# A change to a kernel

A Trainium2 kernel in raw Bass. Each change is traced through the code before it is run; then its result is given, and at the end why.

## The inputs

From the reference program:

~~~python
kernel_name = 'mk_gnn_resnorm_d4_gnn_r8_607a3d'
~~~

The reference program's inputs, by name, type and shape:

~~~text
x: float32 [6250, 128]
src: int32 [100000]
dst: int32 [100000]
edge_attr_10: float32 [100000, 10]
edge_attr_3: float32 [100000, 3]
edge_weight1: float32 [100000, 1]
L0_gnn_gate_w: float32 [266, 128]
L0_gnn_gate_b: float32 [128]
L0_gnn_cand_w: float32 [266, 128]
L0_gnn_cand_b: float32 [128]
L0_gnn_bn_gamma: float32 [128]
L0_gnn_bn_beta: float32 [128]
L1_gnn_w_in: float32 [128, 128]
L1_gnn_b_in: float32 [128]
L1_gnn_w_au: float32 [128, 8]
L1_gnn_b_au: float32 [8]
L1_gnn_w_av: float32 [128, 8]
L1_gnn_w1: float32 [128, 128]
L1_gnn_b1: float32 [128]
L1_gnn_w2: float32 [128, 128]
L1_gnn_b2: float32 [128]
L2_gnn_W0: float32 [128, 128]
L2_gnn_b0: float32 [128]
L2_gnn_W1: float32 [128, 128]
L2_gnn_b1: float32 [128]
L2_gnn_W2: float32 [128, 128]
L2_gnn_b2: float32 [128]
L3_gnn_Wq: float32 [128, 128]
L3_gnn_bq: float32 [128]
L3_gnn_Wk: float32 [128, 128]
L3_gnn_bk: float32 [128]
L3_gnn_Wv: float32 [128, 128]
L3_gnn_bv: float32 [128]
L3_gnn_We1: float32 [128, 1]
L3_gnn_be1: float32 [128]
L3_gnn_We2: float32 [8, 128]
L3_gnn_be2: float32 [8]
L3_gnn_Wo: float32 [128, 128]
L3_gnn_bo: float32 [128]
L3_gnn_ln_g: float32 [128]
L3_gnn_ln_b: float32 [128]
~~~

## The kernel

This version passes the check below. Parts that the changes do not touch are left out, as marked.

~~~python
from contextlib import ExitStack
import numpy as np
import concourse.bass as bass
# ... lines 4 to 9 stand in the diff
P = 128
N = 6250
E = 100000
D = 128
H = 8
HD = D // H
EF = 10
B = -(-N // P)
NP = B * P
LAST = N - (B - 1) * P
COLS = -(-E // P)
C = 4
LANES = 4
T = COLS + B
T = -(-T // (C * LANES)) * C * LANES
# ... lines 25 to 30 stand in the diff
SG = 17
NSG = COLS // SG
# ... lines 33 to 38 left out
    at = 0
# ... lines 40 to 49 left out
def over0(v):
    return not isinstance(v, int) or v > 0
# ... lines 52 to 59 stand in the diff
def bc_last(ap, n):
    return ap.unsqueeze(len(ap.shape)).to_broadcast([*ap.shape, n])
def chunk_loop(eng, body, peel=2):
    for it in range(peel):
# ... lines 64 to 66 left out
    for it in range(ITERS, ITERS + 2):
        body(it)
def at_stage(it, lane, lag):
    if isinstance(it, int):
        c = LANES * it + lane - lag
        return (c, c % LANES) if 0 <= c < NCH else None
    return it * LANES + (lane - lag), (lane - lag) % LANES
# ... lines 74 to 85 left out
def load_and_sort(nc, K, io, late, x):
    ctx = ExitStack()
    with ctx:
        sb, ps = ctx_tools(nc, ctx)
# ... lines 90 to 92 left out
        pos = {"s": sb("src_pos", [P, COLS]), "d": sb("dst_pos", [P, T])}
        pos_i = {"s": sb("src_pos_i", [P, COLS], I32), "d": late.pos}
        blk = sb("blk", [P, COLS])
        mask = sb("mask", [P, COLS])
# ... lines 97 to 102 stand in the diff
        tile_no = sb("tile_no", [P, G])
        past = sb("past", [P, G, B - 1])
        tb_f = sb("tb_f", [P, G])
        tb_i = {"s": sb("tb_s", [P, G], I32), "d": sb("tb_d", [P, G], I32)}
        pad = sb("pad", [P, 104, REC_S])
        pad_d = sb("pad_d", [P, 104, REC_D])
        stage_s = sb("stage_s", [P, 2, SG, REC_S])
        stage_i = sb("stage_i", [P, 2, SG], I32)
        p_cnt = {"s": ps("p_cnt_s", [P, 2, 64]), "d": ps("p_cnt_d", [P, 2, 64])}
        new = Sems(nc, K.used_sems, "sort")
        loaded, consts, chain, counted, summed = new("loaded", "consts", "chain", "counted", "summed")
# ... lines 114 to 120 stand in the diff
        def _(sp):
            sp.dma_start(key["s"][:], io["src"]).then_inc(loaded, 16)
            sp.dma_start(key["d"][:], io["dst"]).then_inc(loaded, 16)
            sp.dma_start(x[:].rearrange("p b d -> p (b d)"), io["x"]).then_inc(loaded, 16)
            sp.dma_start(feats[:].rearrange("p a b -> p (a b)"), io["ef"]).then_inc(loaded, 16)
# ... lines 126 to 133 stand in the diff
                rows = recs[k].rearrange("(a p n) w -> a p (n w)", p=P, n=104)
                for a in range(T // 104):
                    sp.dma_start(rows[a], src[:].rearrange("p n w -> p (n w)")).then_inc(pads_out, 16)
            for n, k in enumerate("sd"):
                sp.wait_ge(map_ready, n + 1)
                sp.dma_start(K.map_dram[k].rearrange("(p n) -> p n", p=P), tb_i[k][:]).then_inc(map_out, 16)
                sp.wait_ge(map_out, 16 * (n + 1))
                sp.dma_start(K.blocks[k][0:1, :], K.map_dram[k][0:T].unsqueeze(0)).then_inc(maps_in, 16)
# ... lines 142 to 157 stand in the diff
                for half in range(2):
                    pool.wait_ge(staged[half], 1 * (it + 1))
                    pool.sem_inc(gate, 1)
                    for j in range(SG):
                        pool.indirect_dma_start(
                            K.rec_s, bass.IndirectOffsetOnAxis(ap=stage_i[:, half, j:j + 1], axis=0),
                            stage_s[:, half, j, :], None,
                            bounds_check=T * P - 1, oob_is_err=False).then_inc(sent[half], 16)
# ... lines 166 to 168 left out
            for half in range(2):
                pool.wait_ge(sent[half], 16 * SG * (NSG // 2))
        @block.scalar
        def _(act):
            act.wait_ge(loaded, 16 * n_loads)
            act.wait_ge(pos_ready, 1)
            def fill(it):
                for half in range(2):
                    cols = bass.ds((it * 2 + half) * SG, SG)
                    if over0(it):
                        act.wait_ge(sent[half], 16 * SG * it)
# ... lines 180 to 182 left out
                    nc.scalar.activation(dst[:, :, 1], whole["d"][:, cols], ACT.Copy)
                    nc.scalar.activation(dst[:, :, 2:2 + EF], feats[:, cols, :], ACT.Copy)
                    nc.scalar.activation(dst[:, :, 2 + EF], length[:, cols], ACT.Copy).then_inc(staged[half], 1)
            fill(0)
            with act.Fori(1, NSG // 2) as it:
# ... lines 188 to 198 stand in the diff
            def link(ins):
                count[0] += 1
                ins.then_inc(chain, 1)
                dve.wait_ge(chain, count[0])
# ... lines 203 to 212 stand in the diff
                link(dve.tensor_scalar(key[k][:], key[k][:], 7, None, ALU.arith_shift_right))
                link(dve.tensor_copy(blk[:], key[k][:]))
                link(dve.scalar_tensor_tensor(out=local[k][:], in0=blk[:], scalar=-float(P), in1=whole[k][:],
                                              op0=ALU.mult, op1=ALU.add))
            for n, k in enumerate("sd"):
                if n == 1:
                    dve.wait_ge(summed, 1)
# ... lines 220 to 225 left out
                dve.wait_ge(summed, n + 1)
# ... lines 227 to 251 left out
def load_order(nc, K, k):
    ctx = ExitStack()
    with ctx:
        sb, ps = ctx_tools(nc, ctx)
        groups = [(g * P, min(P, T - g * P)) for g in range(-(-T // P))]
# ... lines 257 to 272 stand in the diff
        def _(pe):
            for n, (t0, nt) in enumerate(groups):
                pe.wait_ge(row_in[n % 2], 16 * (n // 2 + 1))
                if n >= 2:
                    pe.wait_ge(copied, n - 1)
                v = rows[0:nt, n % 2, 0:P * words].rearrange("t (e w) -> t w e", w=words)
                for i, w in enumerate([0, 1, REC_S - 1][:3 if k == "s" else 2]):
                    mm = pe.transpose(turned[:, n % 2, i, 0:nt], v[:, w, :], K.ident[0:nt, 0:nt])
                mm.then_inc(turned_in, 1)
        @block.vector
        def _(dve):
            for n, (t0, nt) in enumerate(groups):
                dve.wait_ge(turned_in, n + 1)
                dve.tensor_copy(K.key[k][:, t0:t0 + nt], turned[:, n % 2, 0, 0:nt])
                last = dve.tensor_copy(K.other[k][:, t0:t0 + nt], turned[:, n % 2, 1, 0:nt])
# ... lines 288 to 293 stand in the diff
        sb, ps = ctx_tools(nc, ctx)
        group = sb(f"{stage}_group", [P, G, D])
        turned = sb(f"{stage}_turned", [P, G, P])
        result = sb(f"{stage}_result", [P, G, max(o[1] for o in outs)])
        p_turn = ps(f"{stage}_p_turn", [P, 2, 4, P])
        p_out = ps(f"{stage}_p_out", [P, 4, 512])
        new = Sems(nc, K.used_sems, stage)
        picked, turns, turned_in, product, taken, stored = new(
# ... lines 302 to 305 left out
        block = ctx.enter_context(nc.Block())
# ... lines 307 to 310 left out
        def _(act):
            def body(it):
                if over0(it):
                    act.wait_ge(turns, it)
                nc.scalar.activation(group[:], nodes[:, bass.ds(it * G, G), :], ACT.Copy).then_inc(picked, 1)
                act.wait_ge(turns, it + 1)
                if over0(it):
                    act.wait_ge(product, it * n_out)
                nc.scalar.activation(turned[:, 0:4, :], p_turn[:, 0, :, :], ACT.Copy)
                nc.scalar.activation(turned[:, 4:G, :], p_turn[:, 1, 0:G - 4, :], ACT.Copy).then_inc(turned_in, 1)
            body(0)
            with act.Fori(1, NG) as it:
                body(it)
        @block.tensor
        def _(pe):
            def body(it):
                pe.wait_ge(picked, it + 1)
                if over0(it):
                    pe.wait_ge(turned_in, it)
                for i in range(G):
                    mm = pe.transpose(p_turn[:, i // 4, i % 4, :], group[:, i, :], K.ident[:])
                mm.then_inc(turns, 1)
                pe.wait_ge(turned_in, it + 1)
                for o, (w, n, _, _) in enumerate(outs):
                    if over0(it * n_out + o):
                        pe.wait_ge(taken, it * n_out + o)
                    for i in range(G):
                        mm = pe.matmul(product_of(n, i), turned[:, i, :], w, start=True, stop=True)
                    mm.then_inc(product, 1)
# ... lines 340 to 343 left out
        def _(pool):
            if clear is not None:
                pool.memset(clear[:], 0.0)
        @block.vector
        def _(dve):
            def body(it):
                for o, (_, n, bias, target) in enumerate(outs):
                    dve.wait_ge(product, it * n_out + o + 1)
                    if o in drams:
                        before = it * len(drams) + drams.index(o)
                        if over0(before):
                            dve.wait_ge(stored, before * 16)
                    per = 512 // n if n >= 128 else 4
                    for a in range(0, G, per):
# ... lines 358 to 360 left out
                        if bias is None:
                            last = dve.tensor_copy(dst, p)
                        else:
                            last = dve.tensor_tensor(dst, p, bc_mid(bias, m), ALU.add)
                    last.then_inc(taken, 1)
# ... lines 366 to 369 left out
        def _(sp):
            def body(it):
                for o in drams:
                    table, col, width = outs[o][3]
                    sp.wait_ge(taken, it * n_out + o + 1)
                    rows = table.rearrange("(b n) f -> n b f", n=P)
                    sp.dma_start(rows[:, bass.ds(it * G, G), col:col + width], result[:, :, 0:width]).then_inc(stored, 16)
            if drams:
                body(0)
                with sp.Fori(1, NG) as it:
                    body(it)
                sp.wait_ge(stored, 16 * NG * len(drams))
def on_vector(nc, K, stage, program):
    with ExitStack() as ctx:
        new = Sems(nc, K.used_sems, stage)
        chain, asked, answered = new("chain", "asked", "answered")
        block = ctx.enter_context(nc.Block())
        todo = []
        @block.vector
        def _(dve):
            count = [0]
            def link(ins):
                count[0] += 1
                ins.then_inc(chain, 1)
                dve.wait_ge(chain, count[0])
            def scalar_step(out, in_, func, **kw):
                todo.append((out, in_, func, kw))
                dve.sem_inc(asked, 1)
                dve.wait_ge(answered, len(todo))
            program(dve, link, scalar_step)
        @block.scalar
        def _(act):
            for n, (out, in_, func, kw) in enumerate(todo):
                act.wait_ge(asked, n + 1)
                nc.scalar.activation(out, in_, func, **kw).then_inc(answered, 1)
def layer_norm(dve, link, scalar_step, K, t, tmp, scale=None, shift=None):
# ... lines 406 to 418 left out
class Edges:
    def __init__(self, nc, K, k):
        self.nc, self.K, self.k = nc, K, k
    def pick_others(self, act, out, c):
        return self.nc.scalar.activation(out, self.K.other[self.k][:, bass.ds(c * C, C)], ACT.Copy)
# ... lines 424 to 429 stand in the diff
def edge_pass0(nc, K, own, agg, late):
    ctx = ExitStack()
    with ctx:
        sb, ps = ctx_tools(nc, ctx)
        ed = Edges(nc, K, "s")
        idx = sb("e0_idx", [P, LANES, C], I32)
# ... lines 436 to 458 stand in the diff
        block = ctx.enter_context(nc.Block())
        @block.gpsimd
        def _(pool):
            def body(it):
                for lane in range(LANES):
                    if (at := at_stage(it, lane, 0)) is not None:
# ... lines 465 to 475 left out
                        for i in range(C):
                            pool.indirect_dma_start(
                                K.rec_d, bass.IndirectOffsetOnAxis(ap=late_i[:, l % 2, i:i + 1], axis=0),
                                late_rec[:, l % 2, i, :], None,
                                bounds_check=T * P - 1, oob_is_err=False).then_inc(late_out[l % 2], 16)
            chunk_loop(pool, body)
            for half in range(2):
                pool.wait_ge(late_out[half], 16 * C * NCH // 2)
        @block.sync
        def _(sp):
            chunks = K.rec_s.rearrange("(c t e) w -> e c t w", t=C, e=P)
            def body(it):
                for lane in range(LANES):
# ... lines 489 to 495 stand in the diff
        @block.scalar
        def _(act):
            act.preload_act_table_set(EXP_LN_SET)
            def body(it):
                for lane in range(LANES):
                    if (at := at_stage(it, lane, 0)) is not None:
                        c, l = at
                        if over0(c - LANES + 1):
                            act.wait_ge(far_in[l], 64 * (lane_turn(it, lane, 0) - 1))
                        ed.pick_others(act, idx[:, l, :], c).then_inc(picked, 1)
                        if over0(c - 1):
                            act.wait_ge(late_out[l % 2], 16 * C * half_turns(it, lane))
                        nc.scalar.activation(late_i[:, l % 2, :], late.pos[:, bass.ds(c * C, C)], ACT.Copy)
                        nc.scalar.activation(late_rec[:, l % 2], late.rec[:, bass.ds(c * C, C), :], ACT.Copy
                                             ).then_inc(late_set, 1)
                    if (at := at_stage(it, lane, 2)) is not None:
                        c, l = at
# ... lines 513 to 520 stand in the diff
                        nc.scalar.activation(low[:, l % 2], low[:, l % 2], ACT.Exp).then_inc(sig_done, 1)
                    if (at := at_stage(it, lane, 3)) is not None:
                        c, l = at
# ... lines 524 to 531 left out
        def _(pe):
            regs = [pe.alloc_register(f"e0_pe{i}") for i in range(C)]
            def body(it):
# ... lines 535 to 561 stand in the diff
                        for i in range(C):
                            mm = pe.matmul(p_agg[:, l % 2, i, :], S[:, l, i, :], low[:, l % 2, i, :],
                                           start=True, stop=True)
                        mm.then_inc(summed, 1)
            chunk_loop(pe, body)
# ... lines 567 to 579 stand in the diff
                        if over0(c - 1):
                            dve.wait_ge(summed, c - 1)
                        dve.scalar_tensor_tensor(out=low[:, l % 2], in0=z[:, l % 2, :, 0:D], scalar=0.0,
                                                 in1=soft[:, l % 2, :, 0:D], op0=ALU.min, op1=ALU.subtract)
# ... lines 584 to 586 left out
                    if (at := at_stage(it, lane, 3)) is not None:
                        c, l = at
                        dve.wait_ge(z_done, c + 1)
                        dve.wait_ge(far_in[l], 64 * lane_turn(it, lane, 3))
                        dve.tensor_tensor(z[:, l % 2], p_z[:, l % 2], far[:, l], ALU.add).then_inc(z_read, 1)
                    if (at := at_stage(it, lane, 4)) is not None:
                        c, l = at
                        dve.wait_ge(sig_done, c + 1)
                        dve.tensor_tensor(low[:, l % 2], low[:, l % 2], z[:, l % 2, :, D:2 * D], ALU.mult).then_inc(msg_done, 1)
# ... lines 596 to 599 left out
def lane_turn(it, lane, lag):
    return (LANES * it + lane - lag) // LANES + 1 if isinstance(it, int) else it + (lane - lag) // LANES + 1
def half_turns(it, lane):
    return (LANES * it + lane) // 2
def add_to_blocks(dve, ed, regs, c, agg, p, n, summed, added):
    blocks = ed.block_values(dve, regs, c)
    dve.wait_ge(summed, c + 1)
# ... lines 607 to 632 left out
def batch_norm(nc, K, agg, tmp):
    with ExitStack() as ctx:
        sb, ps = ctx_tools(nc, ctx)
        p_sum = ps("bn_p_sum", [P, 2, 512])
        mean, rstd = sb("bn_mean", [P, D]), sb("bn_rstd", [P, D])
        new = Sems(nc, K.used_sems, "bn")
        chain, mean_sum, squares, var_sum, asked, rooted = new("chain", "mean_sum", "squares", "var_sum", "asked", "rooted")
        block = ctx.enter_context(nc.Block())
        def column_sums(pe, bank, src, done):
            for b in range(B):
                rows = P if b < B - 1 else LAST
                mm = pe.matmul(p_sum[:, bank, 0:D], K.ones[0:rows, :], src[0:rows, b, :],
# ... lines 645 to 647 left out
        def _(pe):
            column_sums(pe, 0, agg, mean_sum)
            pe.wait_ge(squares, 1)
            column_sums(pe, 1, tmp, var_sum)
        @block.scalar
        def _(act):
            act.wait_ge(asked, 1)
            nc.scalar.activation(mean[:], rstd[:], ACT.Sqrt).then_inc(rooted, 1)
# ... lines 656 to 658 left out
            def link(ins):
                count[0] += 1
                ins.then_inc(chain, 1)
                dve.wait_ge(chain, count[0])
# ... lines 663 to 671 left out
def edge_pass1a(nc, K, peak):
    ctx = ExitStack()
    with ctx:
        sb, ps = ctx_tools(nc, ctx)
        ed = Edges(nc, K, "d")
        R = C * H
        idx = sb("m1_idx", [P, LANES, C], I32)
        far = sb("m1_far", [P, LANES, C, D + H])
        S = sb("m1_S", [P, 2, C, P])
        a_u = sb("m1_au", [P, 2, C, H])
        keys = sb("m1_keys", [P, 2, C, H])
        same = sb("m1_same", [R, 2, P + 1])
# ... lines 684 to 690 left out
        p_turn = ps("m1_p_turn", [R, 2, 2, 2 * P])
        p_back = ps("m1_p_back", [P, 2, 2, 4 * R * 2])
        p_max = ps("m1_p_max", [P, 2, C, 2 * P])
        new = Sems(nc, K.used_sems, "m1")
# ... lines 695 to 697 left out
        hot, laid, turned, scanned, scan_steps, returned, copied, spread, maxed = new(
            "hot", "laid", "turned", "scanned", "scan_steps", "returned", "copied", "spread", "maxed")
        cleared, cand_steps, pe_gate = new("cleared", "cand_steps", "pe_gate")
        block = ctx.enter_context(nc.Block())
# ... lines 702 to 718 left out
        def _(sp):
            chunks = K.spill1.rearrange("(c e t) w -> e c t w", t=C, e=P)
            def body(it):
                for lane in range(LANES):
                    if (at := at_stage(it, lane, 2)) is not None:
                        c, l = at
                        sp.wait_ge(far_in[l], 64 * lane_turn(it, lane, 2))
                        sp.dma_start(chunks[:, bass.ds(c, 1), :, :].rearrange("e c t w -> e c (t w)"),
                                     far[:, l:l + 1, :, :].rearrange("p o t w -> p o (t w)")).then_inc(spilled[l], 16)
            chunk_loop(sp, body)
            for l in range(LANES):
                sp.wait_ge(spilled[l], 16 * ITERS)
# ... lines 731 to 832 left out
def edge_pass1b(nc, K, own, agg):
    ctx = ExitStack()
    with ctx:
        sb, ps = ctx_tools(nc, ctx)
        ed = Edges(nc, K, "d")
        M = D + H + 1
        far = sb("a1_far", [P, LANES, C, D + H])
        S = sb("a1_S", [P, 4, C, P])
        ST = sb("a1_ST", [P, 2, C * P])
# ... lines 842 to 844 left out
        p_turn = ps("a1_p_turn", [P, C * P])
        p_own = ps("a1_p_own", [P, 2, C, P])
        p_agg = ps("a1_p_agg", [P, 2, C, 2 * P])
        new = Sems(nc, K.used_sems, "a1")
        far_in = new("far_in0", "far_in1", "far_in2", "far_in3")
        hot, turned, kept, owned, steps, exped, msg_done, summed, added, cleared = new(
            "hot", "turned", "kept", "owned", "steps", "exped", "msg_done", "summed", "added", "cleared")
        block = ctx.enter_context(nc.Block())
        @block.sync
        def _(sp):
            chunks = K.spill1.rearrange("(c e t) w -> e c t w", t=C, e=P)
            def body(it):
                for lane in range(LANES):
                    if (at := at_stage(it, lane, 0)) is not None:
                        c, l = at
                        if over0(c - LANES + 1):
                            sp.wait_ge(msg_done, c - LANES + 1)
                        sp.dma_start(far[:, l:l + 1, :, :].rearrange("p o t w -> p o (t w)"),
                                     chunks[:, bass.ds(c, 1), :, :].rearrange("e c t w -> e c (t w)")
                                     ).then_inc(far_in[l], 16)
            chunk_loop(sp, body)
# ... lines 866 to 961 left out
        sb, _ = ctx_tools(nc, ctx)
# ... lines 963 to 971 left out
                def _(sp):
                    rows = K.table1.rearrange("(b n) f -> n b f", n=P)
                    sp.dma_start(rows[:, :, 0:D], h[:]).then_inc(out, 16)
                    sp.wait_ge(out, 16)
# ... lines 976 to 1004 left out
    ctx = ExitStack()
    with ctx:
        sb, ps = ctx_tools(nc, ctx)
        ed = Edges(nc, K, "d")
# ... lines 1009 to 1011 left out
        S = sb(f"{s}_S", [P, 2, C, P])
        p_agg = ps(f"{s}_p_agg", [P, 2, C, D])
        new = Sems(nc, K.used_sems, s)
        picked, gate = new("picked", "gate")
        far_in = new("far_in0", "far_in1", "far_in2", "far_in3")
        hot, summed, added = new("hot", "summed", "added")
        block = ctx.enter_context(nc.Block())
# ... lines 1019 to 1034 left out
        def _(act):
            def body(it):
                for lane in range(LANES):
                    if (at := at_stage(it, lane, 0)) is not None:
                        c, l = at
                        if over0(c - LANES + 1):
                            act.wait_ge(far_in[l], 64 * (lane_turn(it, lane, 0) - 1))
                        ed.pick_others(act, idx[:, l, :], c).then_inc(picked, 1)
            chunk_loop(act, body)
# ... lines 1044 to 1059 left out
        def _(dve):
            regs = [dve.alloc_register(f"{s}_dve{i}") for i in range(C)]
            def body(it):
                for lane in range(LANES):
                    if (at := at_stage(it, lane, 1)) is not None:
                        c, l = at
                        if over0(c - 1):
                            dve.wait_ge(summed, c - 1)
                        ed.one_hot(dve, S[:, l % 2], c).then_inc(hot, 1)
                    if (at := at_stage(it, lane, 2)) is not None:
                        c, l = at
                        add_to_blocks(dve, ed, regs, c, agg, p_agg[:, l % 2], D, summed, added)
            chunk_loop(dve, body)
def layer2(nc, K, x, root):
    with ExitStack() as ctx:
        sb, _ = ctx_tools(nc, ctx)
# ... lines 1076 to 1085 left out
                def _(sp, i=i, out=out):
                    sp.dma_start(K.table2[i].rearrange("(b n) f -> n b f", n=P), agg[:]).then_inc(out, 16)
                    sp.wait_ge(out, 16)
# ... lines 1089 to 1099 left out
def edge_pass3a(nc, K, q, logit):
    ctx = ExitStack()
    with ctx:
        sb, ps = ctx_tools(nc, ctx)
        ed = Edges(nc, K, "s")
# ... lines 1105 to 1107 left out
        S = sb("l3_S", [P, 2, C, P])
        ST = sb("l3_ST", [P, 2, C * P])
        LT = sb("l3_LT", [C, 2, P])
# ... lines 1111 to 1114 left out
        p_turn = ps("l3_p_turn", [P, C * P])
# ... lines 1116 to 1119 left out
        new = Sems(nc, K.used_sems, "l3")
# ... lines 1121 to 1123 left out
        hot, turned, kept, q_done, hid_in, hid_out, biased, multiplied, steps = new(
            "hot", "turned", "kept", "q_done", "hid_in", "hid_out", "biased", "multiplied", "steps")
        block = ctx.enter_context(nc.Block())
# ... lines 1127 to 1143 left out
        def _(sp):
            chunks = K.spill3.rearrange("(c e t) w -> e c t w", t=C, e=P)
            def body(it):
                for lane in range(LANES):
                    if (at := at_stage(it, lane, 2)) is not None:
                        c, l = at
                        sp.wait_ge(far_in[l], 64 * lane_turn(it, lane, 2))
                        sp.dma_start(chunks[:, bass.ds(c, 1), :, :], far[:, l:l + 1, :, D:2 * D]).then_inc(spilled[l], 16)
            chunk_loop(sp, body)
            for l in range(LANES):
                sp.wait_ge(spilled[l], 16 * ITERS)
# ... lines 1155 to 1247 left out
        sb, ps = ctx_tools(nc, ctx)
        cut, turn, real = sb("cut", [P, T]), sb("turn", [P, T]), sb("real", [P, T])
        most, row, diag = sb("most", [P, H]), sb("row", [H, 1]), sb("diag", [H, H])
        every = sb("every", [P, H])
        p_row, p_all = ps("p_row", [H, P]), ps("p_all", [P, H])
        new = Sems(nc, K.used_sems, "cut")
        chain, turned, asked, answered, ready, crossed = new("chain", "turned", "asked", "answered", "ready", "crossed")
        block = ctx.enter_context(nc.Block())
# ... lines 1256 to 1258 left out
            def link(ins):
                count[0] += 1
                ins.then_inc(chain, 1)
                dve.wait_ge(chain, count[0])
# ... lines 1263 to 1292 left out
        def _(pe):
            pe.wait_ge(ready, 1)
            pe.transpose(p_row[:], most[:], K.ident[:]).then_inc(crossed, 1)
            pe.wait_ge(ready, 2)
            pe.matmul(p_all[:], K.ones[0:H, :], diag[:], start=True, stop=True).then_inc(crossed, 1)
        @block.scalar
        def _(act):
            act.wait_ge(asked, 1)
            nc.scalar.activation(cut[:], turn[:], ACT.Sin).then_inc(answered, 1)
            act.wait_ge(asked, 2)
            nc.scalar.activation(logit[:], logit[:], ACT.Exp).then_inc(answered, 1)
def edge_pass3b(nc, K, weight, agg):
    ctx = ExitStack()
    with ctx:
        sb, ps = ctx_tools(nc, ctx)
        ed = Edges(nc, K, "s")
        M = D + H
        far = sb("v3_far", [P, LANES, C, D])
        S = sb("v3_S", [P, 2, C, P])
        msg = sb("v3_msg", [P, 2, C, M])
        p_agg = ps("v3_p_agg", [P, 2, C, 2 * P])
        new = Sems(nc, K.used_sems, "v3")
        far_in = new("far_in0", "far_in1", "far_in2", "far_in3")
        hot, weights_in, msg_done, summed, added, cleared = new(
            "hot", "weights_in", "msg_done", "summed", "added", "cleared")
        block = ctx.enter_context(nc.Block())
        @block.sync
        def _(sp):
            chunks = K.spill3.rearrange("(c e t) w -> e c t w", t=C, e=P)
            def body(it):
                for lane in range(LANES):
                    if (at := at_stage(it, lane, 0)) is not None:
                        c, l = at
                        if over0(c - LANES + 1):
                            sp.wait_ge(msg_done, c - LANES + 1)
                        sp.dma_start(far[:, l:l + 1, :, :], chunks[:, bass.ds(c, 1), :, :]).then_inc(far_in[l], 16)
            chunk_loop(sp, body)
        @block.scalar
        def _(act):
            def body(it):
                for lane in range(LANES):
                    if (at := at_stage(it, lane, 2)) is not None:
                        c, l = at
                        if over0(c - 1):
                            act.wait_ge(summed, c - 1)
                        nc.scalar.activation(msg[:, l % 2, :, D:M], weight[:, bass.ds(c * C, C), :], ACT.Copy
                                             ).then_inc(weights_in, 1)
            chunk_loop(act, body)
        @block.tensor
        def _(pe):
            def body(it):
                for lane in range(LANES):
                    if (at := at_stage(it, lane, 2)) is not None:
# ... lines 1346 to 1350 left out
                        for i in range(C):
                            mm = pe.matmul(p_agg[:, l % 2, i, 0:M], S[:, l % 2, i, :], msg[:, l % 2, i, :],
# ... lines 1353 to 1356 left out
        def _(dve):
# ... lines 1358 to 1360 left out
            def body(it):
                for lane in range(LANES):
                    if (at := at_stage(it, lane, 2)) is not None:
# ... lines 1364 to 1369 left out
                        dve.wait_ge(far_in[l], 16 * lane_turn(it, lane, 2))
                        for i in range(C):
                            mm = dve.tensor_tensor(msg[:, h, i, 0:D].rearrange("p (h d) -> p h d", h=H),
                                                   far[:, l, i, :].rearrange("p (h d) -> p h d", h=H),
                                                   bc_last(msg[:, h, i, D:M], HD), ALU.mult)
                        mm.then_inc(msg_done, 1)
# ... lines 1376 to 1381 left out
        sb, _ = ctx_tools(nc, ctx)
# ... lines 1383 to 1406 left out
def layers(nc, top, K, io):
# ... lines 1408 to 1419 left out
    with nc.Block() as block:
        @block.sync
        def _(sp):
            sp.dma_start(io["out"], x[:].rearrange("p b d -> p (b d)")).then_inc(stored, 16)
            sp.wait_ge(stored, 16)
class Late:
    def __init__(self, nc, ctx):
        self.pos = ctx.enter_context(nc.sbuf_tensor("late_pos", [P, T], I32))
        self.rec = ctx.enter_context(nc.sbuf_tensor("late_rec", [P, T, REC_D], F32))
class Kept:
    def __init__(self, nc, ctx):
        def sb(name, shape, dt=F32):
# ... lines 1432 to 1442 stand in the diff
        self.length = sb("len_sorted", [P, T])
# ... lines 1444 to 1449 stand in the diff
        self.table2 = [nc.dram_tensor(f"table2_{i}", [NP, D], F32).ap() for i in range(3)]
        self.table3 = nc.dram_tensor("table3", [NP, 2 * D], F32).ap()
        self.spill1 = nc.dram_tensor("spill1", [T * P, D + H], F32).ap()
        self.spill3 = nc.dram_tensor("spill3", [T * P, D], F32).ap()
# ... lines 1454 to 1456 left out
    def v(self, name):
        a, b = V_COLS[name]
# ... lines 1459 to 1465 stand in the diff
        K = Kept(nc, ctx)
        layers(nc, ctx, K, io)
def lay_out(a):
    a = {k: np.asarray(v) for k, v in a.items()}
    def padded(v, rows, fill=0):
# ... lines 1471 to 1479 left out
    both = np.concatenate([gate, cand], 1)
# ... lines 1481 to 1490 left out
    zeros = np.zeros(H, np.float32)
    for name, v in (("b0", np.concatenate([a["L0_gnn_gate_b"], a["L0_gnn_cand_b"]])), ("b_in1", a["L1_gnn_b_in"]),
# ... lines 1493 to 1495 left out
                    ("b_kv3", np.concatenate([a["L3_gnn_bk"], a["L3_gnn_bv"]])), ("b_bias3", a["L3_gnn_be2"]),
                    ("b_o3", a["L3_gnn_bo"]), ("bn_g", a["L0_gnn_bn_gamma"]), ("bn_b", a["L0_gnn_bn_beta"]),
                    ("ln_g", a["L3_gnn_ln_g"]), ("ln_b", a["L3_gnn_ln_b"])):
# ... lines 1499 to 1510 stand in the diff
    from concourse.bass_utils import run_bass_kernel_spmd
    nc = bacc.Bacc("TRN2", target_bir_lowering=False, num_devices=1)
    arrays = {f"in_{k}": v for k, v in lay_out(inputs).items()}
    io = {k: nc.dram_tensor(f"in_{k}", shape, dt, kind="ExternalInput").ap() for k, (shape, dt) in IO.items()}
    io["out"] = nc.dram_tensor("out", [P, B * D], F32, kind="ExternalOutput").ap()
# ... lines 1516 to 1518 left out
~~~

## The check

Each version is built for the chip and then run in the instruction-level simulator with its race detector on. The run must end, and the outputs must be finite and agree with the reference within bounds. A version can fail by a data race, a semaphore race, a deadlock, NaN or inf, wrong values, a read of memory that it has not written, or a refusal by the build. The simulator fills memory that was never written with NaN and refuses most reads of bytes that still belong to an earlier tile.

## Change 1, to the kernel above

~~~diff
--- before.py
+++ after.py
@@ -4,6 +4,7 @@
 from concourse import mybir
 F32 = mybir.dt.float32
 I32 = mybir.dt.int32
+BF16 = mybir.dt.bfloat16
 ALU = mybir.AluOpType
 ACT = mybir.ActivationFunctionType
 AX = mybir.AxisListType
@@ -25,6 +26,9 @@
 NCH = T // C
 ITERS = NCH // LANES
 REC_S = 2 + EF + 1
+PARTS = 64
+FEAT_PARTS = (0, 0, 0, 1, 1, 2)
+WEIGHT_PARTS = (0, 1, 2, 0, 1, 0)
 REC_D = 2
 G = 7
 NG = B // G
@@ -52,8 +56,8 @@
 def ctx_tools(nc, ctx):
     def sb(name, shape, dt=F32):
         return ctx.enter_context(nc.sbuf_tensor(name, shape, dt))
-    def ps(name, shape):
-        return ctx.enter_context(nc.psum_tensor(name, shape, F32))
+    def ps(name, shape, dt=F32):
+        return ctx.enter_context(nc.psum_tensor(name, shape, dt))
     return sb, ps
 def bc_mid(ap, n):
     return ap.unsqueeze(1).to_broadcast([ap.shape[0], n, ap.shape[1]])
@@ -97,6 +101,10 @@
         rank = sb("rank", [P, COLS])
         feats = sb("feats", [P, COLS, EF])
         length = sb("length", [P, COLS])
+        w_ef, part = sb("w_ef", [P, 2 * D]), sb("part", [P, 3])
+        lane_i, tile_i, col_i = sb("lane_i", [P, P], I32), sb("tile_i", [P, G], I32), sb("col_i", [P, 1], I32)
+        before = sb("before", [P, P])
+        ef_parts = sb("ef_parts", [P, 3, 2 * D])
         cnt = sb("cnt", [P, B])
         few = sb("few", [P, 6, B])
         few_i = sb("few_i", [P, B], I32)
@@ -114,7 +122,7 @@
         pads_set, pads_out, map_ready, map_out = new("pads_set", "pads_out", "map_ready", "map_out")
         pos_ready, gate, maps_in = new("pos_ready", "gate", "maps_in")
         staged, sent = new("staged0", "staged1"), new("sent0", "sent1")
-        n_loads = 9
+        n_loads = 10
         recs = {"s": K.rec_s, "d": K.rec_d}
         block = ctx.enter_context(nc.Block())
         @block.sync
@@ -126,8 +134,9 @@
             sp.dma_start(length[:], io["length"]).then_inc(loaded, 16)
             sp.dma_start(K.W[:], io["weights"]).then_inc(loaded, 16)
             sp.dma_start(K.V[:], io["vectors"]).then_inc(loaded, 16)
-            sp.dma_start(K.w_ef[:], io["w_ef"]).then_inc(loaded, 16)
+            sp.dma_start(w_ef[:], io["w_ef"]).then_inc(loaded, 16)
             sp.dma_start(K.w_len[:], io["w_len"]).then_inc(loaded, 16)
+            sp.dma_start(part[:], io["part"]).then_inc(loaded, 16)
             sp.wait_ge(pads_set, 3)
             for k, src in (("s", pad), ("d", pad_d)):
                 words = recs[k].shape[1]
@@ -142,16 +151,17 @@
             sp.wait_ge(maps_in, 32)
         @block.gpsimd
         def _(pool):
-            pool.iota(K.lane_i[:], pattern=[[1, P]], base=0, channel_multiplier=0).then_inc(consts, 1)
-            pool.iota(K.tile_i[:], pattern=[[1, G]], base=0, channel_multiplier=G).then_inc(consts, 1)
+            pool.iota(lane_i[:], pattern=[[1, P]], base=0, channel_multiplier=0).then_inc(consts, 1)
+            pool.iota(tile_i[:], pattern=[[1, G]], base=0, channel_multiplier=G).then_inc(consts, 1)
+            pool.iota(col_i[:], pattern=[[0, 1]], base=0, channel_multiplier=1).then_inc(consts, 1)
             pool.memset(K.ident[:], 0.0).then_inc(consts, 1)
             pool.memset(K.ones[:], 1.0).then_inc(consts, 1)
             pool.memset(pad[:].rearrange("p n w -> p (n w)"), 0.0).then_inc(pads_set, 1)
             pool.memset(pad_d[:].rearrange("p n w -> p (n w)"), 0.0).then_inc(pads_set, 1)
-            pool.wait_ge(consts, 4)
+            pool.wait_ge(consts, 5)
             pool.affine_select(out=K.ident[:], in_=K.ident[:], compare_op=ALU.not_equal, fill=1.0, base=0,
                                pattern=[[-1, P]], channel_multiplier=1).then_inc(consts, 1)
-            pool.affine_select(out=K.before[:], in_=K.ones[:], compare_op=ALU.is_gt, fill=0.0, base=0,
+            pool.affine_select(out=before[:], in_=K.ones[:], compare_op=ALU.is_gt, fill=0.0, base=0,
                                pattern=[[1, P]], channel_multiplier=-1).then_inc(consts, 1)
             pool.wait_ge(pads_out, 2 * 16 * (T // 104))
             def scatter(it):
@@ -188,11 +198,11 @@
                 fill(it)
         @block.tensor
         def _(pe):
-            pe.wait_ge(consts, 6)
+            pe.wait_ge(consts, 7)
             for n, k in enumerate("sd"):
                 pe.wait_ge(counted, n + 1)
                 pe.matmul(p_cnt[k][:, 0, 0:B], K.ones[:], cnt[:], start=True, stop=True)
-                pe.matmul(p_cnt[k][:, 1, 0:B], K.before[:], cnt[:], start=True, stop=True).then_inc(summed, 1)
+                pe.matmul(p_cnt[k][:, 1, 0:B], before[:], cnt[:], start=True, stop=True).then_inc(summed, 1)
         @block.vector
         def _(dve):
             count = [0]
@@ -203,10 +213,26 @@
             dve.wait_ge(pads_set, 2)
             dve.memset(pad[:, :, 0], -1.0)
             dve.memset(pad_d[:, :, 0], -1.0).then_inc(pads_set, 1)
-            dve.wait_ge(consts, 2)
-            dve.tensor_copy(K.lane[:], K.lane_i[:])
-            link(dve.tensor_copy(tile_no[:], K.tile_i[:]))
+            dve.wait_ge(consts, 3)
+            dve.tensor_copy(K.col[:], col_i[:])
+            dve.tensor_copy(K.lane[:], lane_i[:])
+            link(dve.tensor_copy(tile_no[:], tile_i[:]))
             dve.wait_ge(loaded, 16 * n_loads)
+            high, rest, mid = (ef_parts[:, i, :] for i in range(3))
+            dve.wait_ge(consts, 7)
+            link(dve.tensor_copy(K.ident_bf[:], K.ident[:]))
+            link(dve.tensor_copy(K.w_ef_parts[:], w_ef[:]))
+            link(dve.tensor_copy(high, K.w_ef_parts[:]))
+            link(dve.tensor_tensor(rest, w_ef[:], high, ALU.subtract))
+            link(dve.tensor_copy(K.w_ef_parts[:], rest))
+            link(dve.tensor_copy(mid, K.w_ef_parts[:]))
+            link(dve.tensor_tensor(rest, rest, mid, ALU.subtract))
+            link(dve.tensor_scalar(high, high, part[:, 0:1], None, ALU.mult))
+            link(dve.scalar_tensor_tensor(out=high, in0=mid, scalar=part[:, 1:2], in1=high,
+                                          op0=ALU.mult, op1=ALU.add))
+            link(dve.scalar_tensor_tensor(out=high, in0=rest, scalar=part[:, 2:3], in1=high,
+                                          op0=ALU.mult, op1=ALU.add))
+            link(dve.tensor_copy(K.w_ef_parts[:], high))
             total, nt_end, nt, base, tend, junk = (few[:, i, :] for i in range(6))
             for n, k in enumerate("sd"):
                 link(dve.tensor_copy(whole[k][:], key[k][:]))
@@ -257,16 +283,19 @@
         words = REC_S if k == "s" else REC_D
         rec = K.rec_s if k == "s" else K.rec_d
         rows = sb(f"rows_{k}", [P, 2, P * words])
+        key_rows, len_rows = sb(f"key_rows_{k}", [P, 2, P], BF16), sb(f"len_rows_{k}", [P, 2, P])
         turned = ps(f"turned_{k}", [P, 2, 4, P])
         new = Sems(nc, K.used_sems, f"order_{k}")
         row_in = new("row_in0", "row_in1")
-        turned_in, copied = new("turned", "copied")
+        turned_in, copied, rows_set = new("turned", "copied", "rows_set")
+        key_out, len_out = new("key_out0", "key_out1"), new("len_out0", "len_out1")
         block = ctx.enter_context(nc.Block())
         @block.sync
         def _(sp):
             for n, (t0, nt) in enumerate(groups):
                 if n >= 2:
                     sp.wait_ge(turned_in, n - 1)
+                    sp.wait_ge(rows_set, n - 1)
                 sp.dma_start(rows[0:nt, n % 2, 0:P * words],
                              rec[t0 * P:(t0 + nt) * P, :].rearrange("(t e) w -> t (e w)", e=P)).then_inc(row_in[n % 2], 16)
         @block.tensor
@@ -288,6 +317,31 @@
                 if k == "s":
                     last = dve.tensor_copy(K.length[:, t0:t0 + nt], turned[:, n % 2, 2, 0:nt])
                 last.then_inc(copied, 1)
+        @block.scalar
+        def _(act):
+            for n, (t0, nt) in enumerate(groups):
+                act.wait_ge(row_in[n % 2], 16 * (n // 2 + 1))
+                if n >= 2:
+                    act.wait_ge(key_out[n % 2], 16 * (n // 2))
+                    if k == "s":
+                        act.wait_ge(len_out[n % 2], 16 * (n // 2))
+                v = rows[0:nt, n % 2, 0:P * words].rearrange("t (e w) -> t w e", w=words)
+                last = nc.scalar.activation(key_rows[0:nt, n % 2, :], v[:, 0, :], ACT.Copy)
+                if k == "s":
+                    last = nc.scalar.activation(len_rows[0:nt, n % 2, :], v[:, REC_S - 1, :], ACT.Copy)
+                last.then_inc(rows_set, 1)
+        @block.gpsimd
+        def _(pool):
+            for n, (t0, nt) in enumerate(groups):
+                pool.wait_ge(rows_set, n + 1)
+                pool.dma_start(K.key_rows[k][t0:t0 + nt, :], key_rows[0:nt, n % 2, :]).then_inc(key_out[n % 2], 16)
+                if k == "s":
+                    pool.dma_start(K.len_rows[t0:t0 + nt, :], len_rows[0:nt, n % 2, :]).then_inc(len_out[n % 2], 16)
+            for half in range(2):
+                times = (len(groups) + 1 - half) // 2
+                pool.wait_ge(key_out[half], 16 * times)
+                if k == "s":
+                    pool.wait_ge(len_out[half], 16 * times)
 def node_pass(nc, K, stage, nodes, outs, clear=None):
     ctx = ExitStack()
     with ctx:
@@ -424,6 +478,11 @@
     def one_hot(self, dve, out, c):
         keys = self.K.key[self.k][:, bass.ds(c * C, C)]
         return dve.tensor_tensor(out, bc_mid(self.K.lane[:], C), bc_last(keys, P), ALU.is_equal)
+    def load_rows(self, sp, out, c):
+        rows = self.K.key_rows[self.k].rearrange("t e -> (t e)")[bass.ds(c * (C * P), C * P)]
+        return sp.dma_start(out, rows.unsqueeze(0).to_broadcast([P, C * P]))
+    def hot_nodes(self, dve, out, rows):
+        return dve.tensor_scalar(out, rows, self.K.col[:, 0:1], None, ALU.is_equal)
     def block_values(self, eng, regs, c):
         eng.load(regs, self.K.blocks[self.k][0:1, bass.ds(c * C, C)])
         return [eng.snap(r, min_val=0, max_val=B - 1) for r in regs]
@@ -436,23 +495,27 @@
         far = sb("e0_far", [P, LANES, C, 2 * D])
         rec = sb("e0_rec", [P, LANES, C * REC_S])
         S = sb("e0_S", [P, 4, C, P])
+        rows = sb("e0_rows", [P, LANES, C * P], BF16)
         ST = sb("e0_ST", [P, 2, C * P])
-        FT = sb("e0_FT", [C * REC_S, 2, P])
+        parts = sb("e0_parts", [P, 2, C, PARTS], BF16)
+        rest = sb("e0_rest", [P, 2, C, EF])
+        FT = sb("e0_FT", [P, 2, C // 2, P], BF16)
         z = sb("e0_z", [P, 2, C, 2 * D])
         soft = sb("e0_soft", [P, 2, C, 2 * D])
         low = sb("e0_low", [P, 2, C, D])
         late_i = sb("e0_late_i", [P, 2, C], I32)
         late_rec = sb("e0_late_rec", [P, 2, C, REC_D])
-        p_turn = ps("e0_p_turn", [P, C * P])
-        p_feat = ps("e0_p_feat", [C * REC_S, P])
+        p_feat = ps("e0_p_feat", [P, 2, C // 2, 4 * P], BF16)
         p_z = ps("e0_p_z", [P, 2, C, 2 * D])
         p_agg = ps("e0_p_agg", [P, 2, C, D])
         new = Sems(nc, K.used_sems, "e0")
         picked, gate = new("picked", "gate")
+        rows_in = new("row_in0", "row_in1", "row_in2", "row_in3")
         recs_in = new("rec_in0", "rec_in1", "rec_in2", "rec_in3")
         far_in = new("far_in0", "far_in1", "far_in2", "far_in3")
         hot, turned, kept, z_done, z_read, abs_done, exp_done, ln_done = new(
             "hot", "turned", "kept", "z_done", "z_read", "abs_done", "exp_done", "ln_done")
+        turned_hot, split, split_steps, cleared = new("turned_hot", "split", "split_steps", "cleared")
         halves, sig_done, msg_done, summed, added = new("halves", "sig_done", "msg_done", "summed", "added")
         late_set = new("late_set")[0]
         late_out = new("late_out0", "late_out1")
@@ -489,7 +552,9 @@
                     if (at := at_stage(it, lane, 0)) is not None:
                         c, l = at
                         if over0(c - LANES + 1):
-                            sp.wait_ge(turned, c - LANES + 1)
+                            sp.wait_ge(split, c - LANES + 1)
+                            sp.wait_ge(turned_hot, c - LANES + 1)
+                        ed.load_rows(sp, rows[:, l, :], c).then_inc(rows_in[l], 16)
                         sp.dma_start(rec[:, l, :].rearrange("p (o t w) -> p o t w", o=1, t=C),
                                      chunks[:, bass.ds(c, 1), :, :]).then_inc(recs_in[l], 16)
             chunk_loop(sp, body)
@@ -513,8 +578,7 @@
                         act.wait_ge(turned, c + 1)
                         if over0(c - 1):
                             act.wait_ge(z_done, c - 1)
-                        nc.scalar.activation(FT[:, l % 2, :], p_feat[:], ACT.Copy)
-                        nc.scalar.activation(ST[:, l % 2, :], p_turn[:], ACT.Copy).then_inc(kept, 1)
+                        nc.scalar.activation(FT[:, l % 2], p_feat[:, l % 2, :, 0:P], ACT.Copy).then_inc(kept, 1)
                     if (at := at_stage(it, lane, 4)) is not None:
                         c, l = at
                         act.wait_ge(halves, c + 1)
@@ -535,27 +599,31 @@
                 for lane in range(LANES):
                     if (at := at_stage(it, lane, 2)) is not None:
                         c, l = at
-                        pe.wait_ge(hot, c + 1)
-                        pe.wait_ge(recs_in[l], 16 * lane_turn(it, lane, 2))
-                        if over0(c):
-                            pe.wait_ge(kept, c)
-                        for i in range(C):
-                            pe.transpose(p_turn[:, i * P:(i + 1) * P], S[:, l, i, :], K.ident[:])
-                        pe.transpose(p_feat[:], rec[:, l, :], K.ident[:]).then_inc(turned, 1)
+                        pe.wait_ge(split, c + 1)
+                        if over0(c - 1):
+                            pe.wait_ge(kept, c - 1)
+                        for j in range(C // 2):
+                            mm = pe.transpose(p_feat[:, l % 2, j, 0:P],
+                                              parts[:, l % 2, 2 * j:2 * j + 2, :].rearrange("p t w -> p (t w)"),
+                                              K.ident_bf[:])
+                        mm.then_inc(turned, 1)
                     if (at := at_stage(it, lane, 3)) is not None:
                         c, l = at
                         blocks = ed.block_values(pe, regs, c)
                         pe.wait_ge(kept, c + 1)
+                        pe.wait_ge(turned_hot, c + 1)
                         if over0(c - 1):
                             pe.wait_ge(z_read, c - 1)
                         for i in range(C):
                             pe.matmul(p_z[:, l % 2, i, :], ST[:, l % 2, i * P:(i + 1) * P],
                                       own[:, bass.ds(blocks[i], 1), :], start=True, stop=False)
-                            mm = pe.matmul(p_z[:, l % 2, i, :], FT[:, l % 2, :], K.w_ef[:, i, :],
-                                           start=False, stop=True)
+                            k0 = (i % 2) * PARTS
+                            mm = pe.matmul(p_z[:, l % 2, i, :], FT[k0:k0 + PARTS, l % 2, i // 2, :],
+                                           K.w_ef_parts[k0:k0 + PARTS, :], start=False, stop=True)
                         mm.then_inc(z_done, 1)
                     if (at := at_stage(it, lane, 5)) is not None:
                         c, l = at
+                        pe.wait_ge(hot, c + 1)
                         pe.wait_ge(msg_done, c + 1)
                         if over0(C * (c - 1)):
                             pe.wait_ge(added, C * (c - 1))
@@ -567,13 +635,36 @@
         @block.vector
         def _(dve):
             regs = [dve.alloc_register(f"e0_dve{i}") for i in range(C)]
-            def body(it):
-                for lane in range(LANES):
+            dve.memset(parts[:], 0.0).then_inc(cleared, 1)
+            dve.wait_ge(cleared, 1)
+            def body(it):
+                for lane in range(LANES):
+                    if (at := at_stage(it, lane, 1)) is not None:
+                        c, l = at
+                        h = l % 2
+                        dve.wait_ge(recs_in[l], 16 * lane_turn(it, lane, 1))
+                        if over0(c - 1):
+                            dve.wait_ge(turned, c - 1)
+                        feats = rec[:, l, :].rearrange("p (t w) -> p t w", w=REC_S)[:, :, 2:2 + EF]
+                        high, mid, low_p = (parts[:, h, :, a * EF:b * EF] for a, b in ((0, 3), (3, 5), (5, 6)))
+                        dve.tensor_copy(high.rearrange("p t (r f) -> p t r f", f=EF),
+                                        feats.unsqueeze(2).to_broadcast([P, C, 3, EF])).then_inc(split_steps, 1)
+                        dve.wait_ge(split_steps, 3 * c + 1)
+                        dve.tensor_tensor(rest[:, h], feats, high[:, :, 0:EF], ALU.subtract).then_inc(split_steps, 1)
+                        dve.wait_ge(split_steps, 3 * c + 2)
+                        dve.tensor_copy(mid.rearrange("p t (r f) -> p t r f", f=EF),
+                                        rest[:, h].unsqueeze(2).to_broadcast([P, C, 2, EF])).then_inc(split_steps, 1)
+                        dve.wait_ge(split_steps, 3 * c + 3)
+                        dve.tensor_tensor(low_p, rest[:, h], mid[:, :, 0:EF], ALU.subtract).then_inc(split, 1)
                     if (at := at_stage(it, lane, 2)) is not None:
                         c, l = at
                         if over0(c - LANES + 1):
                             dve.wait_ge(summed, c - LANES + 1)
                         ed.one_hot(dve, S[:, l], c).then_inc(hot, 1)
+                        dve.wait_ge(rows_in[l], 16 * lane_turn(it, lane, 2))
+                        if over0(c - 1):
+                            dve.wait_ge(z_done, c - 1)
+                        ed.hot_nodes(dve, ST[:, l % 2, :], rows[:, l, :]).then_inc(turned_hot, 1)
                     if (at := at_stage(it, lane, 4)) is not None:
                         c, l = at
                         dve.wait_ge(ln_done, c + 1)
@@ -1432,11 +1523,12 @@
             return ctx.enter_context(nc.sbuf_tensor(name, shape, dt))
         self.used_sems = []
         self.W, self.V = sb("weights", [P, NW]), sb("vectors", [P, NV])
-        self.w_ef = sb("w_ef", [C * REC_S, C, 2 * D])
+        self.w_ef_parts = sb("w_ef_parts", [P, 2 * D], BF16)
+        self.ident_bf = sb("ident_bf", [P, P], BF16)
+        self.col = sb("col", [P, 1])
         self.w_len = sb("w_len", [C, C, D])
-        self.lane_i, self.lane = sb("lane_i", [P, P], I32), sb("lane", [P, P])
-        self.tile_i = sb("tile_i", [P, G], I32)
-        self.ident, self.ones, self.before = sb("ident", [P, P]), sb("ones", [P, P]), sb("before", [P, P])
+        self.lane = sb("lane", [P, P])
+        self.ident, self.ones = sb("ident", [P, P]), sb("ones", [P, P])
         self.key = {k: sb(f"key_{k}", [P, T]) for k in "sd"}
         self.other = {k: sb(f"other_{k}", [P, T], I32) for k in "sd"}
         self.blocks = {k: sb(f"blocks_{k}", [1, T], I32) for k in "sd"}
@@ -1444,6 +1536,8 @@
         self.stat = sb("stat", [P, 2, B])
         self.rec_s = nc.dram_tensor("rec_s", [T * P, REC_S], F32).ap()
         self.rec_d = nc.dram_tensor("rec_d", [T * P, REC_D], F32).ap()
+        self.key_rows = {k: nc.dram_tensor(f"dram_key_rows_{k}", [T, P], BF16).ap() for k in "sd"}
+        self.len_rows = nc.dram_tensor("dram_len_rows", [T, P], F32).ap()
         self.map_dram = {k: nc.dram_tensor(f"map_{k}", [P * G], I32).ap() for k in "sd"}
         self.table0 = nc.dram_tensor("table0", [NP, 2 * D], F32).ap()
         self.table1 = nc.dram_tensor("table1", [NP, D + H], F32).ap()
@@ -1459,7 +1553,7 @@
         return self.V[:, a:b]
 IO = {"x": ([P, B * D], F32), "src": ([P, COLS], I32), "dst": ([P, COLS], I32), "ef": ([P, COLS * EF], F32),
       "length": ([P, COLS], F32), "weights": ([P, NW], F32), "vectors": ([P, NV], F32),
-      "w_ef": ([C * REC_S, C, 2 * D], F32), "w_len": ([C, C, D], F32)}
+      "w_ef": ([P, 2 * D], F32), "part": ([P, 3], F32), "w_len": ([C, C, D], F32)}
 def build(nc, io):
     ctx = ExitStack()
     with ctx:
@@ -1499,12 +1593,16 @@
         lo, hi = V_COLS[name]
         V[:, lo:hi] = v[None, :]
     out["weights"], out["vectors"] = W, V
-    w_ef = np.zeros((C * REC_S, C, 2 * D), np.float32)
+    w_ef, part = np.zeros((P, 2 * D), np.float32), np.zeros((P, 3), np.float32)
+    for half in range(P // PARTS):
+        for j, which in enumerate(WEIGHT_PARTS):
+            at = half * PARTS + j * EF
+            w_ef[at:at + EF] = both[2 * D:]
+            part[at:at + EF, which] = 1
     w_len = np.zeros((C, C, D), np.float32)
     for i in range(C):
-        w_ef[i * REC_S + 2:i * REC_S + 2 + EF, i] = both[2 * D:]
         w_len[i, i] = a["L3_gnn_We1"][:, 0]
-    out["w_ef"], out["w_len"] = w_ef, w_len
+    out["w_ef"], out["part"], out["w_len"] = w_ef, part, w_len
     return {k: np.ascontiguousarray(v) for k, v in out.items()}
 def kernel(**inputs):
     import concourse.bacc as bacc
~~~

### Trace

1. The hunks, in order.
- `BF16`, `PARTS = 64`, `FEAT_PARTS`, `WEIGHT_PARTS`; `ps` takes a dtype.
- `load_and_sort`: local `w_ef`, `part`, `lane_i`, `tile_i`, `col_i`, `before`, `ef_parts`; `n_loads = 10`; a third `iota` shifts the `consts` counts; VectorE builds `K.col`, `K.ident_bf`, `K.w_ef_parts`.
- `load_order`: `key_rows`, `len_rows`, semaphores `rows_set`, `key_out`, `len_out`; new ScalarE and GpSimd blocks store rows to DRAM.
- `Edges`: `load_rows`, `hot_nodes`.
- `edge_pass0`: `rows`, `parts`, `rest`, bf16 `FT` and `p_feat`; `p_turn` removed; new semaphores; SP, ScalarE, TensorE and VectorE bodies changed.
- `Kept`, `IO`, `lay_out`: new tensors and weight layout.

2. Constants. B = 49, COLS = 782, T = 831 rounded up to 832, NCH = 208, ITERS = 52, and `groups` holds six groups of 128 and one of 64.

3. Does `loaded` match? Four loads, then `length`, `W`, `V`, `w_ef`, `w_len`, `part`: ten, so 160 = `16 * n_loads`. The wait is for the full total.

4. Can a `consts` wait be met by the wrong increments? GpSimd increments for three iotas, two memsets and two selects, 7 in all. `pool.wait_ge(consts, 5)` precedes the selects, so only the first five can meet it. Both waits for 7 are totals. `dve.wait_ge(consts, 3)` has the three iotas as first incrementers; the Trainium skill, "GPSIMD Engine Reference", says an instruction completes when all eight cores are done and each core takes instructions in turn, so the third increment implies `col_i` is written. The count equals the number of iotas.

5. The weight split. Every step is wrapped in `link`, so each read of `high`, `rest`, `mid` follows a `chain` wait. `K.ident` is read after `consts` 7, `w_ef` and `part` after `loaded` 160. `ef_parts` slots are written before being read. `K.col` is read in a later block only. Rows 60..63 and 124..127 have zero weight and zero `part`, giving zeros.

6. Do the products pair up? `parts` columns: 0..29 high, 30..49 mid, 50..59 low, 60..63 zero from the memset, which is (0,0,0,1,1,2). `WEIGHT_PARTS` gives (0,1,2,0,1,0): hh, hm, hl, mh, mm, lh. The dropped terms are of relative size near 2^-24. The transpose of tiles `2j, 2j+1` puts tile `i` at partitions `(i % 2) * 64`, group `i // 2`, which is what `FT[k0:k0 + PARTS, l % 2, i // 2, :]` reads, and `lay_out` repeats the weights in both halves. The arithmetic holds.

7. `load_order`. ScalarE at n = 0 waits `row_in0` 16; at n = 2 `row_in0` 32 and `key_out0` 16; at n = 6 `row_in0` 64 and `key_out0` 48. SP reloads slot 0 at n = 2 after `rows_set` 1, and at n = 6 after 5. GpSimd waits `rows_set` n + 1; for "s" the increment rides on the `len_rows` copy behind the `key_rows` copy in ScalarE's strict FIFO. Final waits: half 0 has `times` = 4 (n = 0, 2, 4, 6), half 1 has 3. One DMA is in flight per semaphore. Source and destination dtypes agree; keys -1..127 are exact in bf16. All 832 rows are stored, and chunk 207 reads up to element 106,496 = T·P.

8. Waits removed in `edge_pass0`. TensorE loses `recs_in` (it no longer reads `rec`), and `hot` moves to stage 5, where `S` is read. `rec` and `rows` are now freed by `split` and `turned_hot` at `c - 3`: chunk 4 reloads lane 0 after both reach 1. `parts` slot h is rewritten for c = 2 after `turned` 1. `rest` is rewritten for c = 2 after the `split_steps` waits of chunk 1. `ST` is rewritten for c = 2 after `z_done` 1. `split_steps` counts 3c + 1..3c + 3, ending at 624. Each reuse has its wait.

9. A cycle? Within one lane step s, VectorE splits chunk s − 1 needing `turned` ≥ s − 2, which TensorE gave at step s − 1. `hot_nodes` for chunk s − 2 needs `z_done` ≥ s − 3, also from step s − 1. TensorE stage 3 for chunk s − 3 needs `kept` and `turned_hot` from step s − 1. SP for chunk s needs `split` ≥ s − 3 and `turned_hot` ≥ s − 3, both earlier. These waits point backward.

10. PSUM space. `p_feat`: 2·2·512·2 = 4096 bytes; `p_z`: 2·4·256·4 = 8192; `p_agg`: 2·4·128·4 = 4096. Sum 16,384, exactly eight banks. Each `p_feat` slot is one bank. The transpose into slot 0 for c = 2 waits `kept` 1, ScalarE's read of chunk 0. The bf16 output starts at byte 0 or 1024 with 128 elements, the aligned, even form that the Trainium skill, "PSUM — Partial Sum Buffer", gives as correct. Input, identity and output are all bf16.

11. The `p_z` matmuls. A slot is two banks: tiles 0 and 1 share one, tiles 2 and 3 the other. The order is A0 (fp32, K = 128, `start=True`), F0 (rows 0..63), A1, F1 (rows 64..127), A2, F2, A3, F3. Written-bits: A1 clears the bank after group 0 is closed, and F1 adds on the bits A1 set, so the sums are right in order. Before the change the second matmul began at partition 0; now F1 and F3 begin at partition 64, a different row tile. Is F1 separated from F0 and A1, which write the same bank on all four quadrants? The loop holds no wait between them: only `mm.then_inc(z_done, 1)` on the last. The Trainium skill, "PSUM — Partial Sum Buffer", says different row tiles may not use one bank at the same time, that software must synchronise them, and that two such writes from one tiling mode collide. F0 and F1 are both 64-row tiles, at rows 0 and 64, into one bank. A1 lies between them and uses all rows; matmuls start and end in program order, but that is overlap-permitting order, and whether a full-array matmul in between fences two row tiles the skill does not say. On the printed lines no semaphore orders F0 before F1, first at chunk 0.

12. Remaining. The broadcast source of `load_rows` repeats only on the DRAM side. `dve.memset(parts)` is awaited through `cleared`. `hot_nodes` has a bf16 input and an fp32 pointer scalar, both from partition 0. SBUF in `edge_pass0` grows by about 5 KiB; the total cannot be formed. `dram_len_rows` has no printed reader. Lines 513 to 531 and 567 to 599 are partly left out.

13. Weighing. Semaphore counts, slot reuse, space and values close. The one access left open is step 11: writes from row tiles 0 and 64 into one `p_z` bank with only queue order and an intervening matmul between them. It occurs on every chunk, so the forecast is a PSUM bank conflict at chunk 0, F1; the version should pass only if A1 counts as a fence.

Verdict before the run: it fails with a data race (chance of passing: 42 in 100).

### Result

The version failed with a data race.

~~~text
PsumBankConflict: PSUM bank conflict (core 0): PE WRITE(e0_p_z) and the earlier PE WRITE(e0_p_z) both use PSUM bank 2, partitions 0-31, and nothing orders them: the earlier instruction is PE instruction #178 and engine PE is only synchronized with PE instructions through #174. PSUM collision: two Tensor Engine matmuls from different row tiles (stationary operands at SBUF partitions 0 and 64, tiling mode 64x128) write the same PSUM bank quadrant (partitions 0-127 and 0-127) without ordering. The PE array runs different row tiles of one tiling mode concurrently; on trn2 this is NRT error 1004 (PSUM_COLLISION) at 4 or more fp32 columns per matmul and silently wrong sums at 1-2 columns.
Prior Instruction I-1765 :  PE Matmult out=[dt.float32@e0_p_z_set:[[2048, 128], [1, 256]]] in=[dt.bfloat16@w_ef_parts_set:[[256, 64], [1, 256]], dt.bfloat16@e0_FT_set:[[512, 64], [1, 128]]] start_tensor_calc=False stop_tensor_calc=True tile_size=(64, 128) tile_position=(0, 0) 
Current Instruction I-1773 :  PE Matmult out=[dt.float32@e0_p_z_set+256:[[2048, 128], [1, 256]]] in=[dt.bfloat16@w_ef_parts_set+16384:[[256, 64], [1, 256]], dt.bfloat16@e0_FT_set+32768:[[512, 64], [1, 128]]] start_tensor_calc=False stop_tensor_calc=True tile_size=(64, 128) tile_position=(64, 0) 
~~~

## Trying a fix

Step 11 found it: PE #178 is F1, stationary `FT` at partition 64, and the earlier write is F0 at partition 0; both fill `e0_p_z` bank 2 in mode 64x128. The repair contracts all 128 rows against weights zeroed in the other tile's half, leaving no row tiles.

~~~diff
--- before.py
+++ after.py
@@ -222,9 +222,10 @@
             dve.wait_ge(consts, 7)
             link(dve.tensor_copy(K.ident_bf[:], K.ident[:]))
-            link(dve.tensor_copy(K.w_ef_parts[:], w_ef[:]))
-            link(dve.tensor_copy(high, K.w_ef_parts[:]))
+            rounded = K.w_ef_parts[:, 0, :]
+            link(dve.tensor_copy(rounded, w_ef[:]))
+            link(dve.tensor_copy(high, rounded))
             link(dve.tensor_tensor(rest, w_ef[:], high, ALU.subtract))
-            link(dve.tensor_copy(K.w_ef_parts[:], rest))
-            link(dve.tensor_copy(mid, K.w_ef_parts[:]))
+            link(dve.tensor_copy(rounded, rest))
+            link(dve.tensor_copy(mid, rounded))
             link(dve.tensor_tensor(rest, rest, mid, ALU.subtract))
             link(dve.tensor_scalar(high, high, part[:, 0:1], None, ALU.mult))
@@ -233,5 +234,8 @@
             link(dve.scalar_tensor_tensor(out=high, in0=rest, scalar=part[:, 2:3], in1=high,
                                           op0=ALU.mult, op1=ALU.add))
-            link(dve.tensor_copy(K.w_ef_parts[:], high))
+            link(dve.memset(K.w_ef_parts[:], 0.0))
+            for half in range(2):
+                k0 = half * PARTS
+                link(dve.tensor_copy(K.w_ef_parts[k0:k0 + PARTS, half, :], high[k0:k0 + PARTS, :]))
             total, nt_end, nt, base, tend, junk = (few[:, i, :] for i in range(6))
             for n, k in enumerate("sd"):
@@ -618,7 +622,6 @@
                             pe.matmul(p_z[:, l % 2, i, :], ST[:, l % 2, i * P:(i + 1) * P],
                                       own[:, bass.ds(blocks[i], 1), :], start=True, stop=False)
-                            k0 = (i % 2) * PARTS
-                            mm = pe.matmul(p_z[:, l % 2, i, :], FT[k0:k0 + PARTS, l % 2, i // 2, :],
-                                           K.w_ef_parts[k0:k0 + PARTS, :], start=False, stop=True)
+                            mm = pe.matmul(p_z[:, l % 2, i, :], FT[:, l % 2, i // 2, :],
+                                           K.w_ef_parts[:, i % 2, :], start=False, stop=True)
                         mm.then_inc(z_done, 1)
                     if (at := at_stage(it, lane, 5)) is not None:
@@ -1524,5 +1527,5 @@
         self.used_sems = []
         self.W, self.V = sb("weights", [P, NW]), sb("vectors", [P, NV])
-        self.w_ef_parts = sb("w_ef_parts", [P, 2 * D], BF16)
+        self.w_ef_parts = sb("w_ef_parts", [P, 2, 2 * D], BF16)
         self.ident_bf = sb("ident_bf", [P, P], BF16)
         self.col = sb("col", [P, 1])
~~~

Every `p_z` matmul now starts at partition 0 and spans 128 rows, so the row-tile conflict cannot arise. The unwanted half of `FT` holds finite, written values and meets exact zeros, so sums stay. The new writes go through `link`, which counts itself. `w_ef_parts` grows by 512 bytes per partition, against a total that the printed lines do not give. A later fault hidden by the stop at chunk 0 is the larger risk. Chance of passing: 84 in 100.

The patched version passed the check.

The run confirms that the conflict is gone and the values hold; the patched version was not run on a chip. In the try's cause, "PE #178 is F1" is wrong: the message gives #178 to "the earlier instruction", which is F0. The patch cures the fault by removing the second row tile. It gives up the 64-row contraction and 512 bytes per partition.

## Why change 1 failed

The rule stands in the message and in the Trainium skill, "PSUM — Partial Sum Buffer": different row tiles of one tiling mode must not write one bank × quadrant unsynchronised. Before the change both operands of each feature matmul began at partition 0 for all four tiles, so queue order sufficed. Overlapping row-tile writes do harm a chip (error 1004 from 4 columns up). Whether the intervening matmul prevents the overlap there was not run.

The trace in hindsight. Step 11 decided it: it placed tiles 0 and 1 in one `p_z` bank, named F0 and F1 as row tiles 0 and 64, and found no semaphore between them. The result settles the doubt of steps 11 and 13 for the simulator: A1 does not fence the two row tiles. The patched version leaves the waits of steps 3, 4 and 7 to 9 and the 16,384 bytes of step 10 unchanged and passes. Steps 8, 9 and 12 rested partly on left-out lines: the increments of `ln_done` and `halves` are not printed, and the SBUF total cannot be formed.

To carry over. When a change slices matmul operands to start at partitions in different row tiles (here 0 and 64), work out which outputs share a 2 KiB PSUM bank and a 32-partition quadrant, and look for a semaphore between those matmuls. Queue order, even with a full-array matmul in between, did not order the two row tiles here.
